# A change to a kernel

A Trainium2 kernel in raw Bass for eight cores. Each change is traced through the code before it is run; then its result is given, and at the end why.

## The inputs

From the reference program:

~~~python
kernel_name = 'mk_cond_seq_d2_seqx_r4_c5be8f'
~~~

The reference program's inputs, by name, type and shape, before any split over the cores:

~~~text
x: float32 [64, 64, 256]
cond_256: float32 [64, 64]
L0_cond_norm_w: float32 [256, 64]
L0_cond_up_w: float32 [2048, 256]
L0_cond_down_w: float32 [256, 1024]
L1_cond_Wd: float32 [128, 256]
L1_cond_bd: float32 [128]
L1_cond_Wu: float32 [256, 128]
L1_cond_bu: float32 [256]
L1_cond_Wdd: float32 [32768, 64]
L1_cond_bdd: float32 [32768]
L1_cond_Wdu: float32 [32768, 64]
L1_cond_bdu: float32 [32768]
~~~

## The kernel

This version passes the check below.

~~~python
from contextlib import ExitStack
import concourse.bass as bass
from concourse import mybir
from concourse.alu_op_type import AluOpType as ALU
ACT = mybir.ActivationFunctionType
AX = mybir.AxisListType
F32 = mybir.dt.float32
F32R = mybir.dt.float32r
BF16 = mybir.dt.bfloat16
CORES = 8
P = 128
BATCH, SEQ, D, C = 64, 64, 256, 64
FF, BN = 1024, 128
LOCAL = BATCH // CORES
TOKENS = LOCAL * SEQ
TILES = TOKENS // P
K = D // P
PER = P // SEQ
FC = FF // P
HALF = FF // 2
PIECES = 4
STEPS = 16
CHUNKS = 2 * BN // STEPS
DOWN_CHUNKS = CHUNKS // 2
SLOTS = 7
COLS = K * LOCAL
TILE = 32
BESIDE = P // TILE
COPIES = 3
GROUPS = ((0, 64), (64, 112), (112, P))
LOW_ON_GPSIMD = ((0, 1),)
LOW_ON_VECTOR = ((0, 0), (1, 0), (1, 1), (2, 0), (2, 1), (3, 0), (3, 1))
ROUND = 12582912.0
QMAX = 127.0
DELTA = 0.1
EPS = 1e-6
TINY = 1e-5
WARM = (4, 6, 2)
KEEP_WARM = (8, 2)
LAST_PIECES = ((0, 8), (8, 4), (12, 4))
PORTIONS = [(c, 0, STEPS) for c in range(CHUNKS - 1)] + [(CHUNKS - 1, first, steps) for first, steps in LAST_PIECES]
assert C * K == P and P * K == D and COLS <= TILE and STEPS * TILE <= HALF
def portions_until(matrix, end):
    return sum(matrix * BN <= c * STEPS + first < matrix * BN + end for c, first, _ in PORTIONS)
def build(nc, x_rows, cond_norm, up_w, down_w, gen_w, shared_rows, up_bias, out):
    with ExitStack() as ctx:
        def sb(name, shape, dt=F32):
            return ctx.enter_context(nc.sbuf_tensor(name, shape, dt))
        def sem(name):
            return ctx.enter_context(nc.semaphore(name))
        x_in = sb("x_in", [P, TILES, D])
        cond_norm_sb = sb("cond_norm_sb", [P, LOCAL + D])
        cond, norm = cond_norm_sb[:, 0:LOCAL], cond_norm_sb[0:C, LOCAL:LOCAL + D]
        cond_blocks = sb("cond_blocks", [P, TILE])
        scale_t = sb("scale_t", [P, K, LOCAL])
        up_hi = sb("up_hi", [P, PIECES, K, HALF], F32R)
        up_lo = sb("up_lo", [P, PIECES, K, HALF], F32R)
        down_q = sb("down_q", [P, FC, D], BF16)
        h_all = sb("h_all", [P, TILES, K, P])
        h_hi = sb("h_hi", [P, TILES, K, P], F32R)
        h_lo = sb("h_lo", [P, TILES, K, P], F32R)
        gelu = sb("gelu", [P, 2, HALF])
        hid = sb("hid", [P, 2, FF])
        quant = sb("quant", [P, 2, FF], BF16)
        quant_t = sb("quant_t", [P, 2, FC, P], BF16)
        meansq = sb("meansq", [P, TILES])
        rms = sb("rms", [P, 5, TILES])
        peak = sb("peak", [P, TILES, 4])
        factor = sb("factor", [P, TILES])
        numbers = sb("numbers", [P, 4])
        weight_sum = sb("weight_sum", [P, 3])
        ident = sb("ident", [P, P])
        ident_b = sb("ident_b", [P, P], BF16)
        ones = sb("ones", [P, P])
        x1 = sb("x1", [P, TILES, D])
        x1_t = sb("x1_t", [P, TILES, K, P])
        columns = sb("columns", [P, COPIES, HALF])
        chunk = sb("chunk", [P, SLOTS, STEPS, P])
        base = sb("base", [P, 2, K, P])
        shared_sb = sb("shared_sb", [P, 4 * D + 1])
        down_bias = shared_sb[:, 4 * D:4 * D + 1]
        up_bias_row = sb("up_bias_row", [1, D])
        up_bias_sb = sb("up_bias_sb", [P, D])
        with ExitStack() as start:
            up_raw = start.enter_context(nc.sbuf_tensor("up_raw", [P, PIECES, K, HALF], F32))
            down_raw = start.enter_context(nc.sbuf_tensor("down_raw", [P, FC, D], F32))
            down_size = start.enter_context(nc.sbuf_tensor("down_size", [P, FC, D], BF16))
            square = start.enter_context(nc.sbuf_tensor("square", [P, D], F32))
        w1 = sb("w1", [P, 2, LOCAL, K, P])
        x1_biased = sb("x1_biased", [P, TILES, D])
        out_sb = sb("out_sb", [P, TILES * D])
        down_relu = sb("down_relu", [P, TOKENS])
        banks = [ctx.enter_context(nc.psum_tensor(f"bank{i}", [P, HALF], F32)) for i in range(4)]
        bank_t = ctx.enter_context(nc.psum_tensor("bank_t", [P, FC, P], BF16))
        bank_y = ctx.enter_context(nc.psum_tensor("bank_y", [P, HALF], F32))
        bank_g = [ctx.enter_context(nc.psum_tensor(f"bank_g{i}", [P, HALF], F32)) for i in range(2)]
        gate_ps, val_ps = [banks[0], banks[2]], [banks[1], banks[3]]
        y_ps, x1_t_ps = [bank[:, 0:D] for bank in (bank_y, *banks[1:4])], bank_y[:, D:2 * D]
        x_t_ps = [bank[:, 0:D] for bank in (*bank_g, *banks[2:4])]
        up_bias_ps = banks[0][:, 0:D]
        down_ps, up_ps = banks[0], banks[1:4]
        cond_norm_in, x_here, down_in, shared_in, up_bias_in = (
            sem(n) for n in ("cond_norm_in", "x_here", "down_in", "shared_in", "up_bias_in"))
        up_in = [sem(f"up_in{n}") for n in range(PIECES)]
        chunk_here = [sem(f"chunk_here{s}") for s in range(SLOTS)]
        last_here = [sem(f"last_here{n}") for n in range(len(LAST_PIECES))]
        cleared, cond_cleared, identf_made, identity_made, ones_made, numbers_made, table_loaded = (
            sem(n) for n in ("cleared", "cond_cleared", "identf_made", "identity_made", "ones_made",
                             "numbers_made", "table_loaded"))
        cond_placed, scale_ready, scale_made = sem("cond_placed"), sem("scale_ready"), sem("scale_made")
        up_hi_made, up_lo_gpsimd, up_lo_vector = sem("up_hi_made"), sem("up_lo_gpsimd"), sem("up_lo_vector")
        weights_summed, weights_total, weight_steps, down_q_made = (
            sem(n) for n in ("weights_summed", "weights_total", "weight_steps", "down_q_made"))
        base_made, up_bias_spread, up_bias_made = (sem(n) for n in ("base_made", "up_bias_spread", "up_bias_made"))
        x_turned, h_scaled, h_hi_made, h_split = (sem(n) for n in ("x_turned", "h_scaled", "h_hi_made", "h_split"))
        squared, rms_steps = sem("squared"), sem("rms_steps")
        gate_ready, val_ready, gelu_done, hid_made = (
            sem(n) for n in ("gate_ready", "val_ready", "gelu_done", "hid_made"))
        peak_steps, hid_rounded, quant_made, quant_turned, quant_copied = (
            sem(n) for n in ("peak_steps", "hid_rounded", "quant_made", "quant_turned", "quant_copied"))
        factor_made, y_ready, x1_made, x1_turned, x1_copied, x1_biased_made = (
            sem(n) for n in ("factor_made", "y_ready", "x1_made", "x1_turned", "x1_copied", "x1_biased_made"))
        portion_made, portion_turned = sem("portion_made"), sem("portion_turned")
        w1_made = [sem(f"w1_{name}_made") for name in ("down", "up")]
        down_ready, relu_done, up_ready, out_made = (
            sem(n) for n in ("down_ready", "relu_done", "up_ready", "out_made"))
        out_stored = [sem(f"out_stored{g}") for g in range(len(GROUPS))]
        RMS_STEPS, PEAK_STEPS = 7, 4
        block = ctx.enter_context(nc.Block())
        def out_cols(g):
            a, b = GROUPS[g]
            return slice(TILES * K * a, TILES * K * b)
        def low_up_block(engine, n, k, made):
            engine.wait_ge(up_hi_made, n * K + k + 1)
            engine.tensor_tensor(up_lo[:, n, k, :], up_raw[:, n, k, :], up_hi[:, n, k, :].bitcast(F32),
                                 ALU.subtract).then_inc(made, 1)
        def place_portion(engine, q):
            c, step, steps = PORTIONS[q]
            matrix, first = c // DOWN_CHUNKS, c % DOWN_CHUNKS * STEPS + step
            cols = slice(first, first + steps)
            made = columns[:, q % COPIES, 0:steps * TILE].rearrange("p (n m) -> p n m", m=TILE)[:, :, 0:COLS]
            shared = base[:, matrix, :, cols].unsqueeze(1).to_broadcast([P, LOCAL, K, steps])
            engine.wait_ge(base_made, 1)
            engine.wait_ge(portion_turned, q + 1)
            engine.tensor_tensor(w1[:, matrix, :, :, cols], made.rearrange("p n (k b) -> p b k n", k=K), shared, ALU.add
                                 ).then_inc(w1_made[matrix], 1)
        @block.sync
        def _(sp):
            def load_up(n):
                sp.dma_start(up_raw[:, n], up_w[n]).then_inc(up_in[n], 16)
            def load_chunk(c):
                slot = c % SLOTS
                if c >= SLOTS:
                    sp.wait_ge(portion_made, c - SLOTS + 1)
                if c < CHUNKS - 1:
                    sp.dma_start(chunk[:, slot], gen_w[c]).then_inc(chunk_here[slot], 16)
                    return
                for (first, steps), here in zip(LAST_PIECES, last_here):
                    piece = slice(first, first + steps)
                    sp.dma_start(chunk[:, slot, piece, :], gen_w[c][:, piece, :]).then_inc(here, 16)
            sp.dma_start(cond_norm_sb[:], cond_norm).then_inc(cond_norm_in, 16)
            load_up(0)
            sp.dma_start(x_in[:], x_rows).then_inc(x_here, 16)
            for n in range(1, PIECES):
                load_up(n)
            load_chunk(0)
            load_chunk(1)
            sp.dma_start(shared_sb[:], shared_rows).then_inc(shared_in, 16)
            sp.dma_start(up_bias_row[:], up_bias).then_inc(up_bias_in, 16)
            sp.dma_start(down_raw[:], down_w).then_inc(down_in, 16)
            for c in range(2, CHUNKS):
                load_chunk(c)
            for g in range(len(GROUPS)):
                sp.wait_ge(out_made, g + 1)
                sp.dma_start(out[:, out_cols(g)], out_sb[:, out_cols(g)]).then_inc(out_stored[g], 16)
            for stored in out_stored:
                sp.wait_ge(stored, 16)
        @block.gpsimd
        def _(pool):
            pool.memset(ones[:], 1.0).then_inc(ones_made, 1)
            minus_half, eps, one_half, magic = (numbers[:, n:n + 1] for n in range(4))
            for place, value in ((minus_half, -0.5), (eps, EPS), (one_half, 1.5), (magic, ROUND)):
                pool.memset(place, value).then_inc(numbers_made, 1)
            pool.memset(ident[:], 0.0).then_inc(cleared, 1)
            pool.wait_ge(cleared, 1)
            pool.affine_select(out=ident[:], in_=ident[:], compare_op=ALU.not_equal, fill=1.0, base=0,
                               pattern=[[-1, P]], channel_multiplier=1).then_inc(identf_made, 1)
            pool.wait_ge(identf_made, 1)
            pool.tensor_copy(ident_b[:], ident[:]).then_inc(identity_made, 1)
            for n, k in LOW_ON_GPSIMD:
                low_up_block(pool, n, k, up_lo_gpsimd)
            v, guess, sq, fix, r = (rms[:, n, :] for n in range(5))
            of_tiles = lambda number: number.to_broadcast([P, TILES])
            pool.wait_ge(numbers_made, 3)
            pool.wait_ge(squared, TILES)
            for n, (result, one, other, op) in enumerate((
                    (v, meansq[:], of_tiles(eps), ALU.add), (guess, v, of_tiles(minus_half), ALU.pow),
                    (sq, guess, guess, ALU.mult), (sq, sq, v, ALU.mult), (fix, sq, of_tiles(minus_half), ALU.mult),
                    (fix, fix, of_tiles(one_half), ALU.add), (r, guess, fix, ALU.mult))):
                if n:
                    pool.wait_ge(rms_steps, n)
                pool.tensor_tensor(result, one, other, op).then_inc(rms_steps, 1)
            for q in range(DOWN_CHUNKS):
                place_portion(pool, q)
            pool.wait_ge(up_bias_made, 1)
            for t in range(TILES):
                pool.wait_ge(x1_made, t + 1)
                pool.tensor_tensor(x1_biased[:, t, :], x1[:, t, :], up_bias_sb[:], ALU.add).then_inc(x1_biased_made, 1)
        @block.scalar
        def _(act):
            def high_up(n):
                act.wait_ge(up_in[n], 16)
                for k in range(K):
                    act.copy(up_hi[:, n, k, :], up_raw[:, n, k, :]).then_inc(up_hi_made, 1)
            def mean_squares(t):
                act.wait_ge(x_here, 16)
                if t:
                    act.wait_ge(squared, t)
                act.activation(square[:], x_in[:, t, :], ACT.Square, scale=D ** -0.5,
                               accum_out=meansq[:, t:t + 1]).then_inc(squared, 1)
            def gelu_half(t, half):
                act.wait_ge(gate_ready, t * 2 + half + 1)
                act.wait_ge(rms_steps, RMS_STEPS)
                if t:
                    act.wait_ge(hid_made, t * 2 + half - 1)
                act.activation(gelu[:, half, :], gate_ps[half][:], ACT.Gelu, scale=rms[:, 4, t:t + 1]
                               ).then_inc(gelu_done, 1)
            def copy_quant(t):
                act.wait_ge(quant_turned, t + 1)
                if t >= 2:
                    act.wait_ge(y_ready, t - 1)
                for n in range(2):
                    blocks = slice(n * FC // 2, (n + 1) * FC // 2)
                    act.copy(quant_t[:, t % 2, blocks, :], bank_t[:, blocks, :]).then_inc(quant_copied, 1)
            def copy_x1(t):
                act.wait_ge(x1_turned, t + 1)
                act.copy(x1_t[:, t].rearrange("p k c -> p (k c)"), x1_t_ps).then_inc(x1_copied, 1)
            def high_h(t):
                act.wait_ge(h_scaled, t + 1)
                act.copy(h_hi[:, t], h_all[:, t]).then_inc(h_hi_made, 1)
            def round_hid(t):
                values = hid[:, t % 2]
                act.wait_ge(peak_steps, (t + 1) * PEAK_STEPS)
                act.activation(values, values, ACT.Identity, scale=peak[:, t, 3:4], bias=magic
                               ).then_inc(hid_rounded, 1)
            magic = numbers[:, 3:4]
            w = down_raw[:].rearrange("p c d -> p (c d)")
            act.wait_ge(numbers_made, 4)
            act.activation(weight_sum[:, 1:2], numbers[:, 0:1], ACT.Gelu).then_inc(table_loaded, 1)
            high_up(0)
            mean_squares(0)
            mean_squares(1)
            high_h(0)
            high_h(1)
            high_up(1)
            mean_squares(2)
            mean_squares(3)
            high_up(2)
            high_up(3)
            gelu_half(0, 0)
            high_h(2)
            gelu_half(0, 1)
            high_h(3)
            gelu_half(1, 0)
            round_hid(0)
            gelu_half(1, 1)
            copy_quant(0)
            gelu_half(2, 0)
            act.wait_ge(down_in, 16)
            act.activation(down_size[:], down_raw[:], ACT.Abs, accum_out=weight_sum[:, 0:1]).then_inc(weights_summed, 1)
            round_hid(1)
            gelu_half(2, 1)
            act.wait_ge(weight_steps, 2)
            act.activation(w, w, ACT.Identity, scale=weight_sum[:, 2:3], bias=magic).then_inc(weight_steps, 1)
            copy_quant(1)
            gelu_half(3, 0)
            round_hid(2)
            gelu_half(3, 1)
            copy_quant(2)
            round_hid(3)
            copy_x1(0)
            copy_x1(1)
            copy_quant(3)
            copy_x1(2)
            copy_x1(3)
            act.wait_ge(up_bias_spread, 1)
            act.copy(up_bias_sb[:], up_bias_ps).then_inc(up_bias_made, 1)
            act.wait_ge(shared_in, 16)
            act.wait_ge(down_ready, 1)
            act.activation(down_relu[:], down_ps[:], ACT.Relu, bias=down_bias).then_inc(relu_done, 1)
        @block.vector
        def _(dve):
            def place_cond():
                dve.memset(cond_blocks[:], 0.0).then_inc(cond_cleared, 1)
                dve.wait_ge(cond_norm_in, 16)
                dve.wait_ge(cond_cleared, 1)
                for k in range(K):
                    rows = slice(k * C, (k + 1) * C)
                    dve.tensor_scalar(cond_blocks[rows, k * LOCAL:(k + 1) * LOCAL], cond[rows, :], DELTA, None,
                                      ALU.mult).then_inc(cond_placed, 1)
            def make_base():
                dve.wait_ge(shared_in, 16)
                dve.scalar_tensor_tensor(out=base[:].rearrange("p m k c -> p (m k c)"), in0=shared_sb[:, 2 * D:4 * D],
                                         scalar=DELTA, in1=shared_sb[:, 0:2 * D], op0=ALU.mult, op1=ALU.add
                                         ).then_inc(base_made, 1)
            def make_scale():
                dve.wait_ge(scale_ready, 1)
                dve.tensor_scalar(scale_t[:].rearrange("p k b -> p (k b)"), bank_y[:, 0:K * LOCAL], 1.0, None,
                                  ALU.add).then_inc(scale_made, 1)
                dve.wait_ge(scale_made, 1)
            def scale_x(t):
                dve.wait_ge(x_turned, t + 1)
                dve.tensor_tensor(h_all[:, t].rearrange("p k (b l) -> p k b l", b=PER),
                                  x_t_ps[t].rearrange("p (k b l) -> p k b l", k=K, b=PER),
                                  scale_t[:, :, t * PER:(t + 1) * PER].unsqueeze(3).to_broadcast([P, K, PER, SEQ]),
                                  ALU.mult).then_inc(h_scaled, 1)
            def low_h(t):
                dve.wait_ge(h_hi_made, t + 1)
                dve.tensor_tensor(h_lo[:, t], h_all[:, t], h_hi[:, t].bitcast(F32), ALU.subtract).then_inc(h_split, 1)
            def gate(t, half):
                dve.wait_ge(gelu_done, t * 2 + half + 1)
                dve.wait_ge(val_ready, t * 2 + half + 1)
                if t >= 2:
                    dve.wait_ge(quant_made, t - 1)
                dve.tensor_tensor(hid[:, t % 2, half * HALF:(half + 1) * HALF], gelu[:, half, :], val_ps[half][:],
                                  ALU.mult).then_inc(hid_made, 1)
            def quantise(t):
                top, clipped, inverse, scale = (peak[:, t, n:n + 1] for n in range(4))
                values, r, done = hid[:, t % 2], rms[:, 4, t:t + 1], t * PEAK_STEPS
                dve.wait_ge(hid_made, t * 2 + 2)
                dve.tensor_reduce(top, values, AX.X, ALU.max, apply_absolute_value=True).then_inc(peak_steps, 1)
                dve.wait_ge(rms_steps, RMS_STEPS)
                dve.wait_ge(peak_steps, done + 1)
                dve.tensor_scalar(clipped, top, r, TINY, ALU.mult, ALU.max).then_inc(peak_steps, 1)
                dve.wait_ge(peak_steps, done + 2)
                dve.reciprocal(inverse, clipped).then_inc(peak_steps, 1)
                dve.wait_ge(peak_steps, done + 3)
                dve.tensor_scalar(scale, inverse, r, QMAX, ALU.mult, ALU.mult).then_inc(peak_steps, 1)
            def clip(t):
                values = hid[:, t % 2]
                dve.wait_ge(hid_rounded, t + 1)
                if t >= 2:
                    dve.wait_ge(quant_turned, t - 1)
                dve.tensor_scalar(quant[:, t % 2], values, ROUND, QMAX, ALU.subtract, ALU.min).then_inc(quant_made, 1)
            def weight_scale():
                mean, inverse = (weight_sum[:, n:n + 1] for n in (1, 2))
                dve.wait_ge(table_loaded, 1)
                dve.wait_ge(weights_total, 1)
                dve.tensor_scalar(mean, bank_y[:, 0:1], 1.0 / (D * FF), TINY, ALU.mult, ALU.max
                                  ).then_inc(weight_steps, 1)
                dve.wait_ge(weight_steps, 1)
                dve.reciprocal(inverse, mean).then_inc(weight_steps, 1)
            def clip_weights():
                w, w_q = (tensor[:].rearrange("p c d -> p (c d)") for tensor in (down_raw, down_q))
                dve.wait_ge(weight_steps, 3)
                dve.tensor_scalar(w_q, w, ROUND, 1.0, ALU.subtract, ALU.min).then_inc(weight_steps, 1)
                dve.wait_ge(weight_steps, 4)
                dve.tensor_scalar(w_q, w_q, -1.0, None, ALU.max).then_inc(down_q_made, 1)
            def residual(t):
                dve.wait_ge(peak_steps, t * PEAK_STEPS + 2)
                dve.tensor_scalar(factor[:, t:t + 1], peak[:, t, 1:2], weight_sum[:, 1:2], 1.0 / QMAX,
                                  ALU.mult, ALU.mult).then_inc(factor_made, 1)
                dve.wait_ge(factor_made, t + 1)
                dve.wait_ge(x_here, 16)
                dve.wait_ge(y_ready, t + 1)
                dve.scalar_tensor_tensor(out=x1[:, t, :], in0=y_ps[t], scalar=factor[:, t:t + 1], in1=x_in[:, t, :],
                                         op0=ALU.mult, op1=ALU.add).then_inc(x1_made, 1)
            def turn_portion(q):
                cols = slice(0, PORTIONS[q][2] * TILE)
                dve.wait_ge(portion_made, q + 1)
                if q >= COPIES:
                    matrix, n = divmod(q - COPIES, DOWN_CHUNKS)
                    dve.wait_ge(w1_made[matrix], n + 1)
                dve.transpose(columns[:, q % COPIES, cols], bank_g[q % 2][:, cols]).then_inc(portion_turned, 1)
            def finish(g):
                a, b = GROUPS[g]
                dve.wait_ge(x1_biased_made, TILES)
                dve.wait_ge(up_ready, g + 1)
                dve.tensor_tensor(out_sb[:, out_cols(g)].rearrange("p (t k c) -> p t k c", t=TILES, k=K),
                                  up_ps[g][:, 0:TILES * K * (b - a)].rearrange("p (t k c) -> p t k c", t=TILES, k=K),
                                  x1_biased[:].rearrange("p t (k c) -> p t k c", k=K)[:, :, :, a:b],
                                  ALU.add).then_inc(out_made, 1)
            place_cond()
            make_scale()
            low_up_block(dve, *LOW_ON_VECTOR[0], up_lo_vector)
            scale_x(0)
            scale_x(1)
            low_h(0)
            scale_x(2)
            low_h(1)
            scale_x(3)
            for n, k in LOW_ON_VECTOR[1:]:
                low_up_block(dve, n, k, up_lo_vector)
            gate(0, 0)
            low_h(2)
            low_h(3)
            gate(0, 1)
            quantise(0)
            turn_portion(0)
            gate(1, 0)
            make_base()
            clip(0)
            gate(1, 1)
            quantise(1)
            turn_portion(1)
            gate(2, 0)
            weight_scale()
            clip(1)
            turn_portion(2)
            gate(2, 1)
            quantise(2)
            turn_portion(3)
            clip_weights()
            gate(3, 0)
            clip(2)
            turn_portion(4)
            gate(3, 1)
            quantise(3)
            residual(0)
            residual(1)
            turn_portion(5)
            clip(3)
            turn_portion(6)
            residual(2)
            turn_portion(7)
            residual(3)
            for q in range(DOWN_CHUNKS, 13):
                turn_portion(q)
                place_portion(dve, q)
            finish(0)
            turn_portion(13)
            place_portion(dve, 13)
            turn_portion(14)
            turn_portion(15)
            place_portion(dve, 14)
            turn_portion(16)
            place_portion(dve, 15)
            turn_portion(17)
            place_portion(dve, 16)
            place_portion(dve, 17)
            finish(1)
            finish(2)
        @block.tensor
        def _(pe):
            def up_product(t, half):
                for n, (bank, ready, used) in enumerate(((gate_ps[half], gate_ready, gelu_done),
                                                         (val_ps[half], val_ready, hid_made))):
                    piece = 2 * half + n
                    pe.wait_ge(h_split, t + 1)
                    if t:
                        pe.wait_ge(used, t * 2 + half - 1)
                    for k in range(K):
                        if t == 0 and (piece, k) in LOW_ON_GPSIMD:
                            pe.wait_ge(up_lo_gpsimd, LOW_ON_GPSIMD.index((piece, k)) + 1)
                        elif t == 0:
                            pe.wait_ge(up_lo_vector, LOW_ON_VECTOR.index((piece, k)) + 1)
                        hi, lo = h_hi[:, t, k, :], h_lo[:, t, k, :]
                        pe.matmul(bank[:], lo, up_hi[:, piece, k, :], start=(k == 0), stop=False)
                        pe.matmul(bank[:], hi, up_lo[:, piece, k, :], start=False, stop=False)
                        last = pe.matmul(bank[:], hi, up_hi[:, piece, k, :], start=False, stop=(k == K - 1))
                    last.then_inc(ready, 1)
            def turn_x(t):
                for k in range(K):
                    cols = slice(k * P, (k + 1) * P)
                    last = pe.transpose(x_t_ps[t][:, cols], x_in[:, t, cols], ident[:])
                last.then_inc(x_turned, 1)
            def turn_quant(t):
                pe.wait_ge(quant_made, t + 1)
                if t:
                    pe.wait_ge(quant_copied, t * 2)
                for c in range(FC):
                    last = pe.transpose(bank_t[:, c, :], quant[:, t % 2, c * P:(c + 1) * P], ident_b[:])
                last.then_inc(quant_turned, 1)
            def down_project(t):
                if t:
                    pe.wait_ge(gelu_done, 2 * TILES)
                    pe.wait_ge(hid_made, 2 * TILES)
                for c in range(FC):
                    if c % (FC // 2) == 0:
                        pe.wait_ge(quant_copied, t * 2 + 1 + c // (FC // 2))
                    last = pe.matmul(y_ps[t], quant_t[:, t % 2, c, :], down_q[:, c, :], start=(c == 0), stop=(c == FC - 1))
                last.then_inc(y_ready, 1)
            def turn_x1(t):
                pe.wait_ge(x1_made, t + 1)
                if t:
                    pe.wait_ge(x1_copied, t)
                for k in range(K):
                    last = pe.transpose(x1_t_ps[:, k * P:(k + 1) * P], x1[:, t, k * P:(k + 1) * P], ident[:])
                last.then_inc(x1_turned, 1)
            def make_portion(q):
                c, first, steps = PORTIONS[q]
                slot = c % SLOTS
                if c < CHUNKS - 1:
                    pe.wait_ge(chunk_here[slot], 16 * (c // SLOTS + 1))
                else:
                    pe.wait_ge(last_here[LAST_PIECES.index((first, steps))], 16)
                if q >= 2:
                    pe.wait_ge(portion_turned, q - 1)
                for n in range(BESIDE):
                    own = slice(n * TILE, (n + 1) * TILE)
                    last = pe.matmul(bank_g[q % 2][own, 0:steps * TILE], cond_blocks[:],
                                     chunk[:, slot, first:first + steps, own], start=True, stop=True,
                                     tile_position=(0, n * TILE))
                last.then_inc(portion_made, 1)
            def adapter_down():
                pe.wait_ge(w1_made[0], portions_until(0, BN))
                pe.wait_ge(x1_copied, TILES)
                pe.wait_ge(up_bias_made, 1)
                for b in range(LOCAL):
                    t, tokens = b // PER, slice(b % PER * SEQ, (b % PER + 1) * SEQ)
                    for k in range(K):
                        last = pe.matmul(down_ps[:, b * SEQ:(b + 1) * SEQ], w1[:, 0, b, k, :], x1_t[:, t, k, tokens],
                                         start=(k == 0), stop=(k == K - 1))
                last.then_inc(down_ready, 1)
            def adapter_up(g):
                first, end = GROUPS[g]
                cols = K * (end - first)
                pe.wait_ge(relu_done, 1)
                pe.wait_ge(x1_made, TILES)
                pe.wait_ge(w1_made[1], portions_until(1, end))
                for b in range(LOCAL):
                    t, rows = b // PER, slice(b % PER * SEQ, (b % PER + 1) * SEQ)
                    last = pe.matmul(up_ps[g][rows, t * cols:(t + 1) * cols], down_relu[:, b * SEQ:(b + 1) * SEQ],
                                     w1[:, 1, b, :, first:end], start=True, stop=True)
                last.then_inc(up_ready, 1)
            def warm(products):
                for _ in range(products):
                    pe.matmul(banks[0][:, 0:P], ones[:], ones[:], start=True, stop=True)
            pe.wait_ge(ones_made, 1)
            warm(WARM[0])
            pe.wait_ge(cond_norm_in, 16)
            for k in range(K):
                last = pe.matmul(bank_y[:, k * LOCAL:(k + 1) * LOCAL], norm[:, k * P:(k + 1) * P], cond[0:C, :],
                                 start=True, stop=True)
            last.then_inc(scale_ready, 1)
            warm(WARM[1])
            pe.wait_ge(identf_made, 1)
            pe.wait_ge(x_here, 16)
            for t in range(TILES):
                turn_x(t)
            warm(WARM[2])
            up_product(0, 0)
            pe.wait_ge(h_scaled, TILES)
            up_product(0, 1)
            pe.wait_ge(cond_placed, K)
            make_portion(0)
            up_product(1, 0)
            pe.wait_ge(identity_made, 1)
            up_product(1, 1)
            make_portion(1)
            turn_quant(0)
            up_product(2, 0)
            make_portion(2)
            pe.wait_ge(weights_summed, 1)
            pe.wait_ge(scale_made, 1)
            pe.matmul(bank_y[:, 0:1], ones[:], weight_sum[:, 0:1], start=True, stop=True).then_inc(weights_total, 1)
            up_product(2, 1)
            make_portion(3)
            turn_quant(1)
            up_product(3, 0)
            make_portion(4)
            up_product(3, 1)
            make_portion(5)
            turn_quant(2)
            pe.wait_ge(gelu_done, 2 * TILES)
            pe.wait_ge(up_bias_in, 16)
            pe.matmul(up_bias_ps, ones[0:1, :], up_bias_row[:], start=True, stop=True).then_inc(up_bias_spread, 1)
            pe.wait_ge(down_q_made, 1)
            down_project(0)
            down_project(1)
            make_portion(6)
            turn_x1(0)
            turn_x1(1)
            down_project(2)
            turn_quant(3)
            make_portion(7)
            turn_x1(2)
            down_project(3)
            make_portion(8)
            turn_x1(3)
            make_portion(9)
            adapter_down()
            make_portion(10)
            make_portion(11)
            make_portion(12)
            adapter_up(0)
            make_portion(13)
            warm(KEEP_WARM[0])
            make_portion(14)
            warm(KEEP_WARM[1])
            for q in range(15, len(PORTIONS)):
                make_portion(q)
            adapter_up(1)
            adapter_up(2)
def shared_layouts(np, up_w, down_w, wd, bd, wu, bu, wdd, bdd, wdu, bdu):
    chunks = lambda a: a.reshape(P, DOWN_CHUNKS, STEPS, P).transpose(1, 0, 2, 3)
    down_gen = chunks(wdd.reshape(BN, K, P, C).transpose(1, 3, 0, 2))
    up_gen = chunks(wdu.reshape(K, P, BN, C).transpose(0, 3, 1, 2))
    down_rows = lambda a: a.reshape(BN, K, P).transpose(2, 1, 0)
    up_rows = lambda a: a.reshape(K, P, BN).transpose(2, 0, 1)
    both = lambda a, b: np.stack([down_rows(a), up_rows(b)], axis=1)
    halves = up_w.reshape(2, 2, HALF, K, P)[::-1].transpose(1, 0, 4, 3, 2)
    return {
        "up_w": halves.reshape(PIECES, P, K, HALF),
        "down_w": down_w.reshape(D, FC, P).transpose(2, 1, 0),
        "gen_w": np.concatenate([down_gen, up_gen]),
        "shared_rows": np.concatenate([both(wd, wu).reshape(P, 2 * D), both(bdd, bdu).reshape(P, 2 * D), bd.reshape(BN, 1)],
                                      axis=1),
        "up_bias": bu.reshape(1, D),
    }
def core_layouts(np, x, cond, norm_w):
    return {
        "x_rows": x.reshape(TILES, P, D).transpose(1, 0, 2),
        "cond_norm": np.tile(np.concatenate([cond.T, norm_w.T], axis=1), (K, 1)),
    }
def kernel(x, cond_256, L0_cond_norm_w, L0_cond_up_w, L0_cond_down_w, L1_cond_Wd, L1_cond_bd, L1_cond_Wu,
           L1_cond_bu, L1_cond_Wdd, L1_cond_bdd, L1_cond_Wdu, L1_cond_bdu):
    import numpy as np
    import concourse.bacc as bacc
    from concourse.bass_utils import run_bass_kernel_spmd
    x, cond = np.asarray(x), np.asarray(cond_256)
    norm_w = np.asarray(L0_cond_norm_w)
    weights = [np.asarray(a) for a in (L0_cond_up_w, L0_cond_down_w, L1_cond_Wd, L1_cond_bd,
                                       L1_cond_Wu, L1_cond_bu, L1_cond_Wdd, L1_cond_bdd, L1_cond_Wdu, L1_cond_bdu)]
    shared = {name: np.ascontiguousarray(a) for name, a in shared_layouts(np, *weights).items()}
    cores = []
    for core in range(CORES):
        own = slice(core * LOCAL, (core + 1) * LOCAL)
        arrays = {name: np.ascontiguousarray(a) for name, a in core_layouts(np, x[own], cond[own], norm_w).items()}
        cores.append({**arrays, **shared})
    nc = bacc.Bacc("TRN2", target_bir_lowering=False, num_devices=1)
    args = {name: nc.dram_tensor(f"in_{name}", a.shape, mybir.dt.from_np(a.dtype), kind="ExternalInput").ap()
            for name, a in cores[0].items()}
    out = nc.dram_tensor("out", [P, TILES * D], F32, kind="ExternalOutput").ap()
    build(nc, **args, out=out)
    r = run_bass_kernel_spmd(nc, [{f"in_{name}": a for name, a in arrays.items()} for arrays in cores],
                             core_ids=list(range(CORES)))
    def joined(made):
        parts = [made[:, TILES * K * a:TILES * K * b].reshape(P, TILES, K, b - a) for a, b in GROUPS]
        return np.concatenate(parts, axis=3).transpose(1, 0, 2, 3).reshape(LOCAL, SEQ, D)
    return np.concatenate([joined(r.results[core]["out"]) for core in range(CORES)])
~~~

## The check

Each version is built for the chip and then run in the instruction-level simulator with its race detector on. The run must end, and the outputs must be finite and agree with the reference within bounds. A version can fail by a data race, a semaphore race, a deadlock, NaN or inf, wrong values, a read of memory that it has not written, or a refusal by the build. The simulator fills memory that was never written with NaN and refuses most reads of bytes that still belong to an earlier tile. The race detector takes semaphore waits and drains, with what follows from them, as order. Queue order serves between TensorE's matmuls and transposes, except in the row-tile case below; on another engine it does not order a compute instruction's write after an earlier compute instruction's read, whatever the distance. It also counts as data races, when nothing orders them, two engines on one PSUM bank and 32-partition quadrant, reads included; two matmuls from different row tiles of one tiling mode into one bank and quadrant; and two Pool instructions in which different Q7 cores both read or both write the same 16 partitions, the cores being counted from each operand's start partition. A wait on an engine's compute instruction covers its earlier compute instructions. Most reads of SBUF or PSUM bytes last written under another tensor's name are refused, padding included.

## Change 1, to the kernel above

~~~diff
--- before.py
+++ after.py
@@ -27,17 +27,19 @@
 TILE = 32
 BESIDE = P // TILE
 COPIES = 3
-GROUPS = ((0, 64), (64, 112), (112, P))
-LOW_ON_GPSIMD = ((0, 1),)
-LOW_ON_VECTOR = ((0, 0), (1, 0), (1, 1), (2, 0), (2, 1), (3, 0), (3, 1))
+GROUPS = ((0, 64), (64, 96), (96, P))
+LOW_ON_GPSIMD = ((3, 1),)
+LOW_ON_VECTOR = ((0, 0), (0, 1), (1, 0), (1, 1), (2, 0), (2, 1), (3, 0))
 ROUND = 12582912.0
 QMAX = 127.0
 DELTA = 0.1
 EPS = 1e-6
 TINY = 1e-5
-WARM = (4, 6, 2)
-KEEP_WARM = (8, 2)
-LAST_PIECES = ((0, 8), (8, 4), (12, 4))
+WARM = (5, 4, 6)
+KEEP_WARM = 5
+PAIRS = 2
+LAST_PIECES = ((0, 8), (8, 4), (12, 2), (14, 2))
+ON_GPSIMD = CHUNKS - 1
 PORTIONS = [(c, 0, STEPS) for c in range(CHUNKS - 1)] + [(CHUNKS - 1, first, steps) for first, steps in LAST_PIECES]
 assert C * K == P and P * K == D and COLS <= TILE and STEPS * TILE <= HALF
 def portions_until(matrix, end):
@@ -72,6 +74,7 @@
         ident = sb("ident", [P, P])
         ident_b = sb("ident_b", [P, P], BF16)
         ones = sb("ones", [P, P])
+        dense = sb("dense", [P, HALF], BF16)
         x1 = sb("x1", [P, TILES, D])
         x1_t = sb("x1_t", [P, TILES, K, P])
         columns = sb("columns", [P, COPIES, HALF])
@@ -104,6 +107,7 @@
         up_in = [sem(f"up_in{n}") for n in range(PIECES)]
         chunk_here = [sem(f"chunk_here{s}") for s in range(SLOTS)]
         last_here = [sem(f"last_here{n}") for n in range(len(LAST_PIECES))]
+        dense_made = sem("dense_made")
         cleared, cond_cleared, identf_made, identity_made, ones_made, numbers_made, table_loaded = (
             sem(n) for n in ("cleared", "cond_cleared", "identf_made", "identity_made", "ones_made",
                              "numbers_made", "table_loaded"))
@@ -122,6 +126,7 @@
             sem(n) for n in ("factor_made", "y_ready", "x1_made", "x1_turned", "x1_copied", "x1_biased_made"))
         portion_made, portion_turned = sem("portion_made"), sem("portion_turned")
         w1_made = [sem(f"w1_{name}_made") for name in ("down", "up")]
+        w1_last_made = sem("w1_last_made")
         down_ready, relu_done, up_ready, out_made = (
             sem(n) for n in ("down_ready", "relu_done", "up_ready", "out_made"))
         out_stored = [sem(f"out_stored{g}") for g in range(len(GROUPS))]
@@ -134,7 +139,13 @@
             engine.wait_ge(up_hi_made, n * K + k + 1)
             engine.tensor_tensor(up_lo[:, n, k, :], up_raw[:, n, k, :], up_hi[:, n, k, :].bitcast(F32),
                                  ALU.subtract).then_inc(made, 1)
-        def place_portion(engine, q):
+        def wait_placed(engine, portions):
+            early = min(portions, ON_GPSIMD)
+            matrix = early > DOWN_CHUNKS
+            engine.wait_ge(w1_made[matrix], early - matrix * DOWN_CHUNKS)
+            if portions > ON_GPSIMD:
+                engine.wait_ge(w1_last_made, portions - ON_GPSIMD)
+        def place_portion(engine, q, placed):
             c, step, steps = PORTIONS[q]
             matrix, first = c // DOWN_CHUNKS, c % DOWN_CHUNKS * STEPS + step
             cols = slice(first, first + steps)
@@ -143,7 +154,7 @@
             engine.wait_ge(base_made, 1)
             engine.wait_ge(portion_turned, q + 1)
             engine.tensor_tensor(w1[:, matrix, :, :, cols], made.rearrange("p n (k b) -> p b k n", k=K), shared, ALU.add
-                                 ).then_inc(w1_made[matrix], 1)
+                                 ).then_inc(placed, 1)
         @block.sync
         def _(sp):
             def load_up(n):
@@ -159,16 +170,14 @@
                     piece = slice(first, first + steps)
                     sp.dma_start(chunk[:, slot, piece, :], gen_w[c][:, piece, :]).then_inc(here, 16)
             sp.dma_start(cond_norm_sb[:], cond_norm).then_inc(cond_norm_in, 16)
-            load_up(0)
             sp.dma_start(x_in[:], x_rows).then_inc(x_here, 16)
-            for n in range(1, PIECES):
+            for n in range(PIECES):
                 load_up(n)
+            sp.dma_start(down_raw[:], down_w).then_inc(down_in, 16)
             load_chunk(0)
-            load_chunk(1)
             sp.dma_start(shared_sb[:], shared_rows).then_inc(shared_in, 16)
             sp.dma_start(up_bias_row[:], up_bias).then_inc(up_bias_in, 16)
-            sp.dma_start(down_raw[:], down_w).then_inc(down_in, 16)
-            for c in range(2, CHUNKS):
+            for c in range(1, CHUNKS):
                 load_chunk(c)
             for g in range(len(GROUPS)):
                 sp.wait_ge(out_made, g + 1)
@@ -187,25 +196,31 @@
                                pattern=[[-1, P]], channel_multiplier=1).then_inc(identf_made, 1)
             pool.wait_ge(identf_made, 1)
             pool.tensor_copy(ident_b[:], ident[:]).then_inc(identity_made, 1)
+            def inverse_rms(pair):
+                tiles = slice(pair * PAIRS, (pair + 1) * PAIRS)
+                v, guess, sq, fix, r = (rms[:, n, tiles] for n in range(5))
+                of_tiles = lambda number: number.to_broadcast([P, PAIRS])
+                pool.wait_ge(squared, (pair + 1) * PAIRS)
+                for n, (result, one, other, op) in enumerate((
+                        (v, meansq[:, tiles], of_tiles(eps), ALU.add), (guess, v, of_tiles(minus_half), ALU.pow),
+                        (sq, guess, guess, ALU.mult), (sq, sq, v, ALU.mult), (fix, sq, of_tiles(minus_half), ALU.mult),
+                        (fix, fix, of_tiles(one_half), ALU.add), (r, guess, fix, ALU.mult))):
+                    if n:
+                        pool.wait_ge(rms_steps, pair * RMS_STEPS + n)
+                    pool.tensor_tensor(result, one, other, op).then_inc(rms_steps, 1)
+            pool.wait_ge(numbers_made, 3)
+            inverse_rms(0)
             for n, k in LOW_ON_GPSIMD:
                 low_up_block(pool, n, k, up_lo_gpsimd)
-            v, guess, sq, fix, r = (rms[:, n, :] for n in range(5))
-            of_tiles = lambda number: number.to_broadcast([P, TILES])
-            pool.wait_ge(numbers_made, 3)
-            pool.wait_ge(squared, TILES)
-            for n, (result, one, other, op) in enumerate((
-                    (v, meansq[:], of_tiles(eps), ALU.add), (guess, v, of_tiles(minus_half), ALU.pow),
-                    (sq, guess, guess, ALU.mult), (sq, sq, v, ALU.mult), (fix, sq, of_tiles(minus_half), ALU.mult),
-                    (fix, fix, of_tiles(one_half), ALU.add), (r, guess, fix, ALU.mult))):
-                if n:
-                    pool.wait_ge(rms_steps, n)
-                pool.tensor_tensor(result, one, other, op).then_inc(rms_steps, 1)
+            inverse_rms(1)
             for q in range(DOWN_CHUNKS):
-                place_portion(pool, q)
+                place_portion(pool, q, w1_made[0])
             pool.wait_ge(up_bias_made, 1)
             for t in range(TILES):
                 pool.wait_ge(x1_made, t + 1)
                 pool.tensor_tensor(x1_biased[:, t, :], x1[:, t, :], up_bias_sb[:], ALU.add).then_inc(x1_biased_made, 1)
+            for q in range(DOWN_CHUNKS, ON_GPSIMD):
+                place_portion(pool, q, w1_made[1])
         @block.scalar
         def _(act):
             def high_up(n):
@@ -220,7 +235,7 @@
                                accum_out=meansq[:, t:t + 1]).then_inc(squared, 1)
             def gelu_half(t, half):
                 act.wait_ge(gate_ready, t * 2 + half + 1)
-                act.wait_ge(rms_steps, RMS_STEPS)
+                act.wait_ge(rms_steps, RMS_STEPS * (t // PAIRS + 1))
                 if t:
                     act.wait_ge(hid_made, t * 2 + half - 1)
                 act.activation(gelu[:, half, :], gate_ps[half][:], ACT.Gelu, scale=rms[:, 4, t:t + 1]
@@ -247,31 +262,31 @@
             w = down_raw[:].rearrange("p c d -> p (c d)")
             act.wait_ge(numbers_made, 4)
             act.activation(weight_sum[:, 1:2], numbers[:, 0:1], ACT.Gelu).then_inc(table_loaded, 1)
-            high_up(0)
             mean_squares(0)
             mean_squares(1)
             high_h(0)
+            high_up(0)
             high_h(1)
             high_up(1)
             mean_squares(2)
+            high_up(2)
             mean_squares(3)
-            high_up(2)
             high_up(3)
             gelu_half(0, 0)
             high_h(2)
+            high_h(3)
             gelu_half(0, 1)
-            high_h(3)
             gelu_half(1, 0)
             round_hid(0)
+            act.wait_ge(down_in, 16)
+            act.activation(down_size[:], down_raw[:], ACT.Abs, accum_out=weight_sum[:, 0:1]).then_inc(weights_summed, 1)
             gelu_half(1, 1)
             copy_quant(0)
             gelu_half(2, 0)
-            act.wait_ge(down_in, 16)
-            act.activation(down_size[:], down_raw[:], ACT.Abs, accum_out=weight_sum[:, 0:1]).then_inc(weights_summed, 1)
             round_hid(1)
-            gelu_half(2, 1)
             act.wait_ge(weight_steps, 2)
             act.activation(w, w, ACT.Identity, scale=weight_sum[:, 2:3], bias=magic).then_inc(weight_steps, 1)
+            gelu_half(2, 1)
             copy_quant(1)
             gelu_half(3, 0)
             round_hid(2)
@@ -329,7 +344,7 @@
                 values, r, done = hid[:, t % 2], rms[:, 4, t:t + 1], t * PEAK_STEPS
                 dve.wait_ge(hid_made, t * 2 + 2)
                 dve.tensor_reduce(top, values, AX.X, ALU.max, apply_absolute_value=True).then_inc(peak_steps, 1)
-                dve.wait_ge(rms_steps, RMS_STEPS)
+                dve.wait_ge(rms_steps, RMS_STEPS * (t // PAIRS + 1))
                 dve.wait_ge(peak_steps, done + 1)
                 dve.tensor_scalar(clipped, top, r, TINY, ALU.mult, ALU.max).then_inc(peak_steps, 1)
                 dve.wait_ge(peak_steps, done + 2)
@@ -369,8 +384,7 @@
                 cols = slice(0, PORTIONS[q][2] * TILE)
                 dve.wait_ge(portion_made, q + 1)
                 if q >= COPIES:
-                    matrix, n = divmod(q - COPIES, DOWN_CHUNKS)
-                    dve.wait_ge(w1_made[matrix], n + 1)
+                    wait_placed(dve, q - COPIES + 1)
                 dve.transpose(columns[:, q % COPIES, cols], bank_g[q % 2][:, cols]).then_inc(portion_turned, 1)
             def finish(g):
                 a, b = GROUPS[g]
@@ -380,65 +394,62 @@
                                   up_ps[g][:, 0:TILES * K * (b - a)].rearrange("p (t k c) -> p t k c", t=TILES, k=K),
                                   x1_biased[:].rearrange("p t (k c) -> p t k c", k=K)[:, :, :, a:b],
                                   ALU.add).then_inc(out_made, 1)
+            dve.memset(dense[:], 1.0).then_inc(dense_made, 1)
             place_cond()
             make_scale()
-            low_up_block(dve, *LOW_ON_VECTOR[0], up_lo_vector)
             scale_x(0)
             scale_x(1)
             low_h(0)
+            low_up_block(dve, *LOW_ON_VECTOR[0], up_lo_vector)
+            low_up_block(dve, *LOW_ON_VECTOR[1], up_lo_vector)
             scale_x(2)
+            scale_x(3)
             low_h(1)
-            scale_x(3)
-            for n, k in LOW_ON_VECTOR[1:]:
+            for n, k in LOW_ON_VECTOR[2:]:
                 low_up_block(dve, n, k, up_lo_vector)
             gate(0, 0)
             low_h(2)
             low_h(3)
             gate(0, 1)
             quantise(0)
+            gate(1, 0)
+            clip(0)
             turn_portion(0)
-            gate(1, 0)
-            make_base()
-            clip(0)
             gate(1, 1)
             quantise(1)
+            weight_scale()
+            make_base()
+            gate(2, 0)
+            clip(1)
             turn_portion(1)
-            gate(2, 0)
-            weight_scale()
-            clip(1)
-            turn_portion(2)
             gate(2, 1)
             quantise(2)
-            turn_portion(3)
             clip_weights()
             gate(3, 0)
             clip(2)
-            turn_portion(4)
+            turn_portion(2)
             gate(3, 1)
             quantise(3)
+            turn_portion(3)
             residual(0)
             residual(1)
+            clip(3)
+            turn_portion(4)
+            residual(2)
             turn_portion(5)
-            clip(3)
-            turn_portion(6)
-            residual(2)
-            turn_portion(7)
             residual(3)
-            for q in range(DOWN_CHUNKS, 13):
+            for q in range(6, 12):
                 turn_portion(q)
-                place_portion(dve, q)
+            turn_portion(12)
             finish(0)
             turn_portion(13)
-            place_portion(dve, 13)
             turn_portion(14)
             turn_portion(15)
-            place_portion(dve, 14)
-            turn_portion(16)
-            place_portion(dve, 15)
-            turn_portion(17)
-            place_portion(dve, 16)
-            place_portion(dve, 17)
             finish(1)
+            place_portion(dve, 15, w1_last_made)
+            for q in range(16, len(PORTIONS)):
+                turn_portion(q)
+                place_portion(dve, q, w1_last_made)
             finish(2)
         @block.tensor
         def _(pe):
@@ -503,7 +514,7 @@
                                      tile_position=(0, n * TILE))
                 last.then_inc(portion_made, 1)
             def adapter_down():
-                pe.wait_ge(w1_made[0], portions_until(0, BN))
+                wait_placed(pe, portions_until(0, BN))
                 pe.wait_ge(x1_copied, TILES)
                 pe.wait_ge(up_bias_made, 1)
                 for b in range(LOCAL):
@@ -517,7 +528,7 @@
                 cols = K * (end - first)
                 pe.wait_ge(relu_done, 1)
                 pe.wait_ge(x1_made, TILES)
-                pe.wait_ge(w1_made[1], portions_until(1, end))
+                wait_placed(pe, DOWN_CHUNKS + portions_until(1, end))
                 for b in range(LOCAL):
                     t, rows = b // PER, slice(b % PER * SEQ, (b % PER + 1) * SEQ)
                     last = pe.matmul(up_ps[g][rows, t * cols:(t + 1) * cols], down_relu[:, b * SEQ:(b + 1) * SEQ],
@@ -525,9 +536,10 @@
                 last.then_inc(up_ready, 1)
             def warm(products):
                 for _ in range(products):
-                    pe.matmul(banks[0][:, 0:P], ones[:], ones[:], start=True, stop=True)
+                    pe.matmul(banks[0][:], dense[:, 0:P], dense[:], start=True, stop=True)
+            pe.wait_ge(dense_made, 1)
+            warm(WARM[0])
             pe.wait_ge(ones_made, 1)
-            warm(WARM[0])
             pe.wait_ge(cond_norm_in, 16)
             for k in range(K):
                 last = pe.matmul(bank_y[:, k * LOCAL:(k + 1) * LOCAL], norm[:, k * P:(k + 1) * P], cond[0:C, :],
@@ -542,25 +554,23 @@
             up_product(0, 0)
             pe.wait_ge(h_scaled, TILES)
             up_product(0, 1)
+            up_product(1, 0)
+            up_product(1, 1)
             pe.wait_ge(cond_placed, K)
             make_portion(0)
-            up_product(1, 0)
             pe.wait_ge(identity_made, 1)
-            up_product(1, 1)
-            make_portion(1)
             turn_quant(0)
-            up_product(2, 0)
-            make_portion(2)
             pe.wait_ge(weights_summed, 1)
             pe.wait_ge(scale_made, 1)
             pe.matmul(bank_y[:, 0:1], ones[:], weight_sum[:, 0:1], start=True, stop=True).then_inc(weights_total, 1)
+            up_product(2, 0)
             up_product(2, 1)
-            make_portion(3)
+            make_portion(1)
             turn_quant(1)
             up_product(3, 0)
-            make_portion(4)
+            make_portion(2)
             up_product(3, 1)
-            make_portion(5)
+            make_portion(3)
             turn_quant(2)
             pe.wait_ge(gelu_done, 2 * TILES)
             pe.wait_ge(up_bias_in, 16)
@@ -568,29 +578,34 @@
             pe.wait_ge(down_q_made, 1)
             down_project(0)
             down_project(1)
-            make_portion(6)
+            make_portion(4)
             turn_x1(0)
             turn_x1(1)
             down_project(2)
             turn_quant(3)
-            make_portion(7)
+            make_portion(5)
             turn_x1(2)
             down_project(3)
+            make_portion(6)
+            turn_x1(3)
+            make_portion(7)
+            adapter_down()
             make_portion(8)
-            turn_x1(3)
             make_portion(9)
-            adapter_down()
+            pe.wait_ge(relu_done, 1)
             make_portion(10)
+            warm(KEEP_WARM)
             make_portion(11)
             make_portion(12)
             adapter_up(0)
+            warm(KEEP_WARM)
             make_portion(13)
-            warm(KEEP_WARM[0])
+            warm(KEEP_WARM)
             make_portion(14)
-            warm(KEEP_WARM[1])
-            for q in range(15, len(PORTIONS)):
+            make_portion(15)
+            adapter_up(1)
+            for q in range(16, len(PORTIONS)):
                 make_portion(q)
-            adapter_up(1)
             adapter_up(2)
 def shared_layouts(np, up_w, down_w, wd, bd, wu, bu, wdd, bdd, wdu, bdu):
     chunks = lambda a: a.reshape(P, DOWN_CHUNKS, STEPS, P).transpose(1, 0, 2, 3)
~~~

### Trace

1. The hunks, in order.
   - Constants: GROUPS becomes (0,64),(64,96),(96,128). The low blocks swap owners. LAST_PIECES has four entries, so PORTIONS has 15+4 = 19. ON_GPSIMD = 15, PAIRS = 2, and WARM/KEEP_WARM change.
   - New buffer `dense` [P,512] BF16; new semaphores `dense_made`, `w1_last_made`.
   - New `wait_placed`; `place_portion` takes its semaphore as an argument.
   - Sync: `x_in` loads before the up pieces, `down_raw` loads before the chunks.
   - Pool: `inverse_rms` runs twice on two tiles each, with the low block (3,1) between. Pool places portions 0..14.
   - Scalar: reordered; `rms_steps` thresholds are 7 or 14.
   - Vector: memset of `dense`, reordering, `wait_placed` in `turn_portion`, placement of 15..18 only.
   - Tensor: `warm` uses `dense` over all of banks[0]; portions come later; extra warms; adapter_up(1) comes before portions 16..18.

2. Space. `dense` adds 1024 B. Rounded, the large buffers are chunk 57344, up_hi+up_lo 32768, the start group 29696, and about 66 KB for the rest. The total is about 187 KB against roughly 208 KiB, far from the limit.

3. Legality and first writer of `dense`. `dve.memset(dense[:], 1.0).then_inc(dense_made, 1)` is the only writer, and `pe.wait_ge(dense_made, 1)` precedes `warm`. Operands are bf16 [128,128] and [128,512], and the output is 512 fp32 columns, exactly one bank. `ones` is still read by the weight-sum and bias products; `pe.wait_ge(ones_made, 1)` comes before both.

4. Does `warm` overwrite live data in banks[0]? The start-up calls precede `up_product(0,0)`, and `x_t_ps` uses bank_g0, bank_g1, banks[2] and banks[3]. The later calls follow `pe.wait_ge(relu_done, 1)`, after ACT has read `down_ps`. The bias read in that bank is covered by `up_bias_made` in `adapter_down`. `up_ps` is banks[1:4]. No conflict.

5. `wait_placed` by hand.
   - portions=1 (q=3): early=1, matrix False, w1_made[0]>=1.
   - portions=8 (adapter_down and q=10): 8>8 is False, w1_made[0]>=8.
   - portions=9 (q=11): w1_made[1]>=1.
   - portions=15 (q=17): w1_made[1]>=7.
   - portions=16 (q=18): w1_made[1]>=7 and w1_last_made>=1.
   - portions=19: 7 and 4.

   Pool gives w1_made[0] 8 increments and w1_made[1] 7 (8..14). DVE gives w1_last_made 4. Each semaphore has one incrementing engine, so no wait can be met by a different engine's increments.

6. The `columns` slots, q%3. Turn 16 (slot 1) waits for 14 placed, which covers reader 13 on Pool. Turn 17 (slot 2) covers 14. Turn 18 (slot 0) covers 15, DVE's own read, through w1_last_made>=1. Every overwrite is ordered after its reader.

7. Group thresholds. portions_until(1,64)=4 gives w1_made[1]>=4; end 96 gives 6 (chunks 8..13, columns 0..95); end 128 gives 7+4=11, so 19. Portion 14 writes columns 96..111 and 15 writes 112..119 while adapter_up(1) reads 64..95: disjoint bytes.

8. Aliasing. By size, w1 (16384 B) fits exactly over `up_raw` (16384 B), if the freed space is reused. Matrix 1 then lies on pieces 2 and 3. Could Pool write there before its own read of `up_raw[:,3,1]`, which queue order does not protect? That read increments `up_lo_gpsimd`. PE waits for it in up_product(0,1), then issues make_portion(0), DVE turns it, and Pool waits portion_turned. PE's waits for up_lo_vector up to 7 lie in the same chain, and Pool's wait up_hi_made>=8 covers ACT. `x1_biased` and `out_sb` over `down_raw` follow x1_made, hence y_ready and down_q_made. `down_relu` follows weights_summed through PE.

9. RMS pairs. Pair 0 waits squared>=2, pair 1 waits squared>=4. Inner waits are pair*7+n: 1..6, then 8..13. The pairs write separate columns of `rms`. Gelu for t=0,1 waits 7, for t=2,3 waits 14; quantise uses the same formula. Pool alone increments. All operands start at partition 0, so each core keeps its own partitions.

10. Start-up order for deadlock. ACT high_h(0) and high_h(1) need scale_x(0), scale_x(1), which DVE issues before any low block. DVE's first two low blocks need up_hi_made>=2, which ACT makes between. scale_x(2) and scale_x(3) depend only on PE's turns, which wait for nothing further. high_up(3) precedes gelu_half(0,0), so Pool's (3,1) and DVE's (3,0) complete.

11. Middle section. DVE's turn_portion(0) needs PE past up_product(1,1), which needs gelu_done>=2 and hid_made>=2, both from tile 0. weight_scale needs weights_total: PE issues it after turn_quant(0), which needs clip(0), already earlier on DVE. ACT's Abs precedes gelu_half(1,1) and needs only down_in. ACT's in-place pass waits weight_steps 2, which DVE makes before gate(2,0). turn_portion(1) needs up_product(2,1), so hid_made>=4, met by gate(1,1). turn_portion(2) needs up_product(3,0), so hid_made>=5, met by gate(2,0). turn_portion(3) needs hid_made>=6 and place 0; base_made is earlier.

12. The weight product writes bank_y after `scale_made`; weight_scale reads it, and down_project(0) waits down_q_made before reusing the bank. make_portion(0) reuses bank_g0 after h_scaled>=4.

13. Late section. clip(3) needs round_hid(3), behind copy_quant(2), which needs y_ready 1: down_project(0) is already issued. turn_portion(5) needs make_portion(5), after turn_quant(3), after clip(3). residual(3) needs copy_quant(3), behind copy_x1(1), which is available. make_portion(6) needs turned>=5. Pool's x1_biased loop needs x1_made 4 and up_bias_made, behind copy_x1(3), behind turn_x1(3), which follows make_portion(6). None of these need portion 8 placed.

14. Tail. turn 11 needs place 8, which Pool reaches after that loop. adapter_up(0) follows make_portion(12) and needs place 11, so turned>=12, given before finish(0). make 15 needs turned>=14: turn 13 follows finish(0). adapter_up(1) needs place 13, so turned>=14. finish(1) follows turn 15 and needs only up_ready 2. Place 15 needs turned 16. make 16, 17, 18 need turned 15, 16, 17. The cycle does not close.

15. DMA. Chunk 7 waits portion_made 1, chunk 15 waits 9; slots are reloaded only after PE's reads. The four last pieces each have their own semaphore, and `LAST_PIECES.index` finds them. A two-step piece uses 64 columns, two 32-wide transpose blocks.

16. Weighing. The riskiest new access is Pool's placement into w1 matrix 1 over `up_raw[:,3]`, closed by `pe.wait_ge(up_lo_gpsimd, ...)` feeding portion_made and portion_turned. Next is the two-semaphore accounting in `wait_placed`, whose values match at 8, 9, 15, 16 and 19. No fault remains; the forecast is a pass.

Verdict before the run: it passes the check (chance of passing: 91 in 100).

### Result

The version passed the check. It also gave the right result on a Trainium2 chip.

## Why change 1 passed

A near version failed with a data race:

~~~text
RaceCondition: Single-core race (core 0)
WRITE(columns) without proper synchronization with prior op READ(columns) which is Pool instruction #47, but this WRITE is only synchronized with Pool instructions through #46.
Prior Instruction I-196 :  PL TensorTensor wait:S[portion_turned]>=15 out=[dt.float32@w1_set+2144:[[4096, 128], [128, 16], [1, 16]]] in=[dt.float32@columns_set+1024:[[1536, 128], [1, 8], [8, 2], [32, 16]], dt.float32@base_set+352:[[512, 128], [0, 8], [128, 2], [1, 16]]] op=AluOpType.add  update:S[w1_up_made]++1
[cut]
~~~

From that version to this one (the hunks that bear on the fault; 2 others are left out):

~~~diff
--- before.py
+++ after.py
@@ -127,4 +127,5 @@
         portion_made, portion_turned = sem("portion_made"), sem("portion_turned")
         w1_made = [sem(f"w1_{name}_made") for name in ("down", "up")]
+        w1_last_made = sem("w1_last_made")
         down_ready, relu_done, up_ready, out_made = (
             sem(n) for n in ("down_ready", "relu_done", "up_ready", "out_made"))
@@ -139,5 +140,11 @@
             engine.tensor_tensor(up_lo[:, n, k, :], up_raw[:, n, k, :], up_hi[:, n, k, :].bitcast(F32),
                                  ALU.subtract).then_inc(made, 1)
-        def place_portion(engine, q):
+        def wait_placed(engine, portions):
+            early = min(portions, ON_GPSIMD)
+            matrix = early > DOWN_CHUNKS
+            engine.wait_ge(w1_made[matrix], early - matrix * DOWN_CHUNKS)
+            if portions > ON_GPSIMD:
+                engine.wait_ge(w1_last_made, portions - ON_GPSIMD)
+        def place_portion(engine, q, placed):
             c, step, steps = PORTIONS[q]
             matrix, first = c // DOWN_CHUNKS, c % DOWN_CHUNKS * STEPS + step
@@ -148,5 +155,5 @@
             engine.wait_ge(portion_turned, q + 1)
             engine.tensor_tensor(w1[:, matrix, :, :, cols], made.rearrange("p n (k b) -> p b k n", k=K), shared, ALU.add
-                                 ).then_inc(w1_made[matrix], 1)
+                                 ).then_inc(placed, 1)
         @block.sync
         def _(sp):
@@ -214,5 +221,5 @@
                 pool.tensor_tensor(x1_biased[:, t, :], x1[:, t, :], up_bias_sb[:], ALU.add).then_inc(x1_biased_made, 1)
             for q in range(DOWN_CHUNKS, ON_GPSIMD):
-                place_portion(pool, q)
+                place_portion(pool, q, w1_made[1])
         @block.scalar
         def _(act):
@@ -378,6 +385,5 @@
                 dve.wait_ge(portion_made, q + 1)
                 if q >= COPIES:
-                    matrix, n = divmod(q - COPIES, DOWN_CHUNKS)
-                    dve.wait_ge(w1_made[matrix], n + 1)
+                    wait_placed(dve, q - COPIES + 1)
                 dve.transpose(columns[:, q % COPIES, cols], bank_g[q % 2][:, cols]).then_inc(portion_turned, 1)
             def finish(g):
@@ -441,8 +447,8 @@
             turn_portion(15)
             finish(1)
-            place_portion(dve, 15)
+            place_portion(dve, 15, w1_last_made)
             for q in range(16, len(PORTIONS)):
                 turn_portion(q)
-                place_portion(dve, q)
+                place_portion(dve, q, w1_last_made)
             finish(2)
         @block.tensor
@@ -523,5 +529,5 @@
                 pe.wait_ge(relu_done, 1)
                 pe.wait_ge(x1_made, TILES)
-                pe.wait_ge(w1_made[1], portions_until(1, end))
+                wait_placed(pe, DOWN_CHUNKS + portions_until(1, end))
                 for b in range(LOCAL):
                     t, rows = b // PER, slice(b % PER * SEQ, (b % PER + 1) * SEQ)
~~~

The easiest place to break was the reuse of the three `columns` slots once placing is split between Pool (8 to 14) and DVE (15 to 18). `turn_portion(17)` rewrites slot 2, which Pool's portion 14 reads. Here `wait_placed(dve, 15)` becomes `w1_made[1] >= 7`. Only Pool adds to that semaphore, seven times, so 7 means portion 14 has completed. DVE's own placements count on `w1_last_made`.

The near version incremented one `w1_made[1]` from both engines. By turn 17 DVE has placed portions 15 and 16, so a wait for 7 could be met without portion 14. The message names the read: `wait:S[portion_turned]>=15`, `columns_set+1024` (slot 2) and `w1_set+2144` (matrix 1, column 96), which is portion 14, Pool #47. The printed part does not name the write, but it must be `turn_portion(17)`: no other write of slot 2 comes after `turn_portion(14)`.

The "through #46" also fits. `finish(1)` stands before DVE's first placement and follows `adapter_up(1)`, whose wait for 6 could then be met only by Pool's placements, through portion 13.

The deciding rule comes from the code and the message: where its threshold can be reached without the reader's increment, a summed count does not say which engine's increments arrived. The read is on Pool and the write on DVE, so no queue order joins them and only a semaphore wait can order the write after the read.

The trace in hindsight. The forecast was right. Steps 5 and 6 decided it: step 5 found that "Each semaphore has one incrementing engine", and step 6 tied turn 17 to reader 14 in slot 2. The near run shows that this is the real risk. Step 16 ranked it second, behind the `w1` over `up_raw` reuse, but had closed both. The pass settles the deadlock walks of steps 10 to 14 and the space total for the simulator and build, and the chip run separately gave the right result.

To carry over. When work that frees a shared buffer slot is split between two engines, check that each reuse wait counts increments from one engine only, or that its threshold cannot be reached without the reader of that slot.
